# Agent attention: waits that guard the block-diagonal q and p buffers moved from the sync engine's spread DMAs to the scalar engine's producers

A Trainium2 kernel in raw Bass, reviewed for correctness before it was run.

## The reference

~~~python
import numpy as np
import jax
import jax.numpy as jnp
def _softmax(x, axis=-1):
    return jax.nn.softmax(x, axis=axis)
def _gelu(x):
    return jax.nn.gelu(x, approximate=True)
def _silu(x):
    return jax.nn.silu(x)
def _sigmoid(x):
    return jax.nn.sigmoid(x)
def _layernorm(x, axis=-1, eps=1e-05):
    m = jnp.mean(x, axis=axis, keepdims=True)
    v = jnp.var(x, axis=axis, keepdims=True)
    return (x - m) / jnp.sqrt(v + eps)
def _scatter_add(tgt, idx, src, axis=0):
    return tgt.at[idx].add(src)
def _segment_sum(src, seg, n):
    return jax.ops.segment_sum(src, seg, n)
kernel_name = 'mk_conv_attn_hybrid_d2_conv_nhwc512_r4_dab20a'
def setup_inputs(seed: int=0):
    np.random.seed(seed)
    _w = jnp.asarray
    def _rec_inputs():
        import jax
        import jax.numpy as jnp
        _gk = jax.random.key(seed)
        x = -0.000125 + 0.9999 * jax.random.normal(jax.random.fold_in(_gk, 1), (32, 16, 32, 128), jnp.float32)
        return x
    x = _rec_inputs()
    def _L0_conv_setup():
        import jax, jax.numpy as jnp
        import numpy as np
        EMB = 128
        HEADS = 8
        N_AGENTS = 16
        SAMPLES = 5
        B, T = (32, 32)
        NEG = -1000000000.0
        key = jax.random.key(seed)
        ks = jax.random.split(key, 12)
        s = 1.0 / np.sqrt(EMB)
        inp = {'x': jax.random.normal(ks[0], (B, N_AGENTS, T, EMB), jnp.float32), 'coalition': jax.random.permutation(ks[1], N_AGENTS).astype(jnp.int32), 'masks': jax.random.randint(ks[2], (SAMPLES, N_AGENTS, N_AGENTS), 0, 2, jnp.int32), 'agent_temporal_mask': jnp.ones((B, T), jnp.int32), 'emb_W': jax.random.normal(ks[3], (N_AGENTS, EMB), jnp.float32), 'Wq': jax.random.uniform(ks[4], (EMB, EMB), jnp.float32, -s, s), 'bq': jnp.zeros((EMB,), jnp.float32), 'Wk': jax.random.uniform(ks[5], (EMB, EMB), jnp.float32, -s, s), 'bk': jnp.zeros((EMB,), jnp.float32), 'Wv': jax.random.uniform(ks[6], (EMB, EMB), jnp.float32, -s, s), 'bv': jnp.zeros((EMB,), jnp.float32), 'Wo': jax.random.uniform(ks[7], (EMB, EMB), jnp.float32, -s, s), 'bo': jnp.zeros((EMB,), jnp.float32)}
        return inp
    _L0_conv_all = _L0_conv_setup()
    _L0_conv_in = {k: v for k, v in _L0_conv_all.items() if k in ('coalition', 'masks', 'agent_temporal_mask', 'emb_W', 'Wq', 'bq', 'Wk', 'bk', 'Wv', 'bv', 'Wo', 'bo')}
    del _L0_conv_all
    def _L1_attn_setup():
        import jax, jax.numpy as jnp
        import numpy as np
        EPS = 1e-06
        H = 8
        def _feature_map(t):
            return jax.nn.elu(t) + 1.0
        key = jax.random.key(seed)
        ks = jax.random.split(key, 4)
        B, L, C = (4, 4096, 128)
        scale = 1.0 / np.sqrt(C)
        x = jax.random.normal(ks[0], (B, L, C), dtype=jnp.float32)
        Wq = jax.random.normal(ks[1], (C, C), dtype=jnp.float32) * scale
        Wk = jax.random.normal(ks[2], (C, C), dtype=jnp.float32) * scale
        Wv = jax.random.normal(ks[3], (C, C), dtype=jnp.float32) * scale
        bq = jnp.zeros((C,), dtype=jnp.float32)
        bk = jnp.zeros((C,), dtype=jnp.float32)
        bv = jnp.zeros((C,), dtype=jnp.float32)
        return {'x': x, 'Wq': Wq, 'bq': bq, 'Wk': Wk, 'bk': bk, 'Wv': Wv, 'bv': bv}
    _L1_attn_all = _L1_attn_setup()
    _L1_attn_in = {k: v for k, v in _L1_attn_all.items() if k in ('Wq', 'bq', 'Wk', 'bk', 'Wv', 'bv')}
    del _L1_attn_all
    def _L1_ffn_setup():
        import jax, jax.numpy as jnp
        import numpy as np
        TOP_K = 2
        def quick_gelu(x):
            return x * jax.nn.sigmoid(1.702 * x)
        key = jax.random.key(seed)
        ks = jax.random.split(key, 6)
        B, S, H, I, E = (8, 1024, 128, 256, 8)
        s_h = 1.0 / np.sqrt(H).astype(np.float32)
        s_i = 1.0 / np.sqrt(I).astype(np.float32)
        return {'hidden_states': jax.random.normal(ks[0], (B, S, H), jnp.float32), 'router_w': jax.random.normal(ks[1], (H, E), jnp.float32) * s_h, 'router_b': jnp.zeros((E,), jnp.float32), 'gate_up_proj': jax.random.normal(ks[2], (E, H, 2 * I), jnp.float32) * s_h, 'gate_up_proj_bias': jnp.zeros((E, 2 * I), jnp.float32), 'down_proj': jax.random.normal(ks[3], (E, I, H), jnp.float32) * s_i, 'down_proj_bias': jnp.zeros((E, H), jnp.float32)}
    _L1_ffn_all = _L1_ffn_setup()
    _L1_ffn_in = {k: v for k, v in _L1_ffn_all.items() if k in ('router_w', 'router_b', 'gate_up_proj', 'gate_up_proj_bias', 'down_proj', 'down_proj_bias')}
    del _L1_ffn_all
    return {'x': x, 'L0_conv_coalition': _L0_conv_in['coalition'], 'L0_conv_masks': _L0_conv_in['masks'], 'L0_conv_agent_temporal_mask': _L0_conv_in['agent_temporal_mask'], 'L0_conv_emb_W': _L0_conv_in['emb_W'], 'L0_conv_Wq': _L0_conv_in['Wq'], 'L0_conv_bq': _L0_conv_in['bq'], 'L0_conv_Wk': _L0_conv_in['Wk'], 'L0_conv_bk': _L0_conv_in['bk'], 'L0_conv_Wv': _L0_conv_in['Wv'], 'L0_conv_bv': _L0_conv_in['bv'], 'L0_conv_Wo': _L0_conv_in['Wo'], 'L0_conv_bo': _L0_conv_in['bo'], 'L1_attn_Wq': _L1_attn_in['Wq'], 'L1_attn_bq': _L1_attn_in['bq'], 'L1_attn_Wk': _L1_attn_in['Wk'], 'L1_attn_bk': _L1_attn_in['bk'], 'L1_attn_Wv': _L1_attn_in['Wv'], 'L1_attn_bv': _L1_attn_in['bv'], 'L1_ffn_router_w': _L1_ffn_in['router_w'], 'L1_ffn_router_b': _L1_ffn_in['router_b'], 'L1_ffn_gate_up_proj': _L1_ffn_in['gate_up_proj'], 'L1_ffn_gate_up_proj_bias': _L1_ffn_in['gate_up_proj_bias'], 'L1_ffn_down_proj': _L1_ffn_in['down_proj'], 'L1_ffn_down_proj_bias': _L1_ffn_in['down_proj_bias']}
def reference(x, L0_conv_coalition, L0_conv_masks, L0_conv_agent_temporal_mask, L0_conv_emb_W, L0_conv_Wq, L0_conv_bq, L0_conv_Wk, L0_conv_bk, L0_conv_Wv, L0_conv_bv, L0_conv_Wo, L0_conv_bo, L1_attn_Wq, L1_attn_bq, L1_attn_Wk, L1_attn_bk, L1_attn_Wv, L1_attn_bv, L1_ffn_router_w, L1_ffn_router_b, L1_ffn_gate_up_proj, L1_ffn_gate_up_proj_bias, L1_ffn_down_proj, L1_ffn_down_proj_bias):
    import jax
    import jax.numpy as jnp
    def _L0_conv_ref(x, coalition, masks, agent_temporal_mask, emb_W, Wq, bq, Wk, bk, Wv, bv, Wo, bo):
        import jax, jax.numpy as jnp
        import numpy as np
        EMB = 128
        HEADS = 8
        N_AGENTS = 16
        SAMPLES = 5
        B, T = (32, 32)
        NEG = -1000000000.0
        b, n_a, t, e = x.shape
        hd = e // HEADS
        xi = jnp.transpose(x, (0, 2, 1, 3)).reshape(b * t, n_a, e)
        xi = xi + emb_W[coalition][None, :, :]
        def proj(W, bias):
            y = jnp.einsum('bae,ef->baf', xi, W) + bias
            return y.reshape(b * t, n_a, HEADS, hd).transpose(0, 2, 1, 3)
        q, k, v = (proj(Wq, bq), proj(Wk, bk), proj(Wv, bv))
        scores = jnp.einsum('bhqd,bhkd->bhqk', q, k) / jnp.sqrt(jnp.float32(hd))
        eye = jnp.eye(n_a, dtype=jnp.float32)
        m = masks.astype(jnp.float32) * (1.0 - eye) + eye
        masked = jnp.where(m[:, None, None, :, :] > 0, scores[None], NEG)
        attn = jax.nn.softmax(masked, axis=-1)
        out_h = jnp.einsum('sbhqk,bhkd->bhqd', attn, v) / SAMPLES
        out = out_h.transpose(0, 2, 1, 3).reshape(b * t, n_a, e)
        out = jnp.einsum('bae,ef->baf', out, Wo) + bo
        return out.reshape(b, t, n_a, e).transpose(0, 2, 1, 3)
    def _L1_attn_ref(x, Wq, bq, Wk, bk, Wv, bv):
        import jax, jax.numpy as jnp
        import numpy as np
        EPS = 1e-06
        H = 8
        def _feature_map(t):
            return jax.nn.elu(t) + 1.0
        B, L, C = x.shape
        D = C // H
        q = (x @ Wq + bq).reshape(B, L, H, D)
        k = (x @ Wk + bk).reshape(B, L, H, D)
        v = (x @ Wv + bv).reshape(B, L, H, D)
        Q = _feature_map(q)
        K = _feature_map(k)
        S = v.shape[1]
        v_scaled = v / S
        KV = jnp.einsum('nshd,nshv->nhdv', K, v_scaled)
        Z = 1.0 / (jnp.einsum('nlhd,nhd->nlh', Q, K.sum(axis=1)) + EPS)
        out = jnp.einsum('nlhd,nhdv,nlh->nlhv', Q, KV, Z) * S
        return out.reshape(B, L, C)
    def _L1_ffn_ref(hidden_states, router_w, router_b, gate_up_proj, gate_up_proj_bias, down_proj, down_proj_bias):
        import jax, jax.numpy as jnp
        import numpy as np
        TOP_K = 2
        def quick_gelu(x):
            return x * jax.nn.sigmoid(1.702 * x)
        B, S, H = hidden_states.shape
        E = router_b.shape[0]
        x = hidden_states.reshape(-1, H)
        T = x.shape[0]
        logits = x @ router_w + router_b
        top_w, sel = jax.lax.top_k(logits, TOP_K)
        top_w = jax.nn.softmax(top_w, axis=-1)
        tok_w = jnp.zeros((T, E), x.dtype).at[jnp.arange(T)[:, None], sel].add(top_w)
        def body(acc, params):
            Wgu, bgu, Wd, bd, w_e = params
            gu = x @ Wgu + bgu
            gate, up = jnp.split(gu, 2, axis=-1)
            act = (up + 1.0) * quick_gelu(gate)
            out = act @ Wd + bd
            return (acc + out * w_e[:, None], None)
        acc0 = jnp.zeros((T, H), x.dtype)
        acc, _ = jax.lax.scan(body, acc0, (gate_up_proj, gate_up_proj_bias, down_proj, down_proj_bias, tok_w.T))
        return acc.reshape(B, S, H)
    def _gn(v, G=32, eps=1e-05):
        B_, H_, W_, C_ = v.shape
        g = v.reshape(B_, H_, W_, G, C_ // G)
        m = jnp.mean(g, axis=(1, 2, 4), keepdims=True)
        s = jnp.var(g, axis=(1, 2, 4), keepdims=True)
        return ((g - m) / jnp.sqrt(s + eps)).reshape(v.shape)
    def _ln_c(v, eps=1e-06):
        m = jnp.mean(v, axis=-1, keepdims=True)
        s = jnp.var(v, axis=-1, keepdims=True)
        return (v - m) / jnp.sqrt(s + eps)
    def _ln_t(v, eps=1e-05):
        m = jnp.mean(v, axis=-1, keepdims=True)
        s = jnp.var(v, axis=-1, keepdims=True)
        return (v - m) / jnp.sqrt(s + eps)
    def _to_tokens(v):
        B_, H_, W_, C_ = v.shape
        return v.reshape(B_, H_ * W_, C_)
    def _from_tokens(t, like):
        return t.reshape(like.shape)
    x = x + _L0_conv_ref(_gn(x), L0_conv_coalition, L0_conv_masks, L0_conv_agent_temporal_mask, L0_conv_emb_W, L0_conv_Wq, L0_conv_bq, L0_conv_Wk, L0_conv_bk, L0_conv_Wv, L0_conv_bv, L0_conv_Wo, L0_conv_bo)
    t = _to_tokens(x)
    t = t + _L1_attn_ref(_ln_t(t), L1_attn_Wq, L1_attn_bq, L1_attn_Wk, L1_attn_bk, L1_attn_Wv, L1_attn_bv)
    t = t + _L1_ffn_ref(_ln_t(t), L1_ffn_router_w, L1_ffn_router_b, L1_ffn_gate_up_proj, L1_ffn_gate_up_proj_bias, L1_ffn_down_proj, L1_ffn_down_proj_bias)
    x = _from_tokens(t, x)
    return x
_drawn_inputs = setup_inputs
def setup_inputs(seed=0):
    import zlib
    import numpy as np
    out = dict(_drawn_inputs(seed))
    spreads = {'L0_conv_bq': (0.0, 0.1),
     'L0_conv_bk': (0.0, 0.8),
     'L0_conv_bv': (0.0, 0.1),
     'L0_conv_bo': (0.0, 0.1),
     'L1_attn_bq': (0.0, 0.509),
     'L1_attn_bk': (0.0, 0.672),
     'L1_attn_bv': (0.0, 0.1),
     'L1_ffn_router_b': (0.0, 0.1),
     'L1_ffn_gate_up_proj_bias': (0.0, 0.1),
     'L1_ffn_down_proj_bias': (0.0, 0.1)}
    factors = {}
    for name, (base, spread) in spreads.items():
        noise = np.random.default_rng([zlib.crc32(name.encode()), seed]).standard_normal(out[name].shape)
        drawn = base * np.exp(spread * noise) if base else spread * noise
        out[name] = jnp.asarray(drawn.astype(out[name].dtype))
    for name, factor in factors.items():
        out[name] = (out[name] * factor).astype(out[name].dtype)
    return out
~~~

## The kernel before

This version passed the check below.

Parts that the change does not touch are left out, as marked.

~~~python
from contextlib import ExitStack
import numpy as np
import concourse.bass as bass
from concourse import mybir
F32, F16, BF16, I32 = mybir.dt.float32, mybir.dt.float16, mybir.dt.bfloat16, mybir.dt.int32
ALU = mybir.AluOpType
ACT = mybir.ActivationFunctionType
AX = mybir.AxisListType
P = 128
B, A, T, C = 32, 16, 32, 128
H, HD = 8, 16
S = 5
TILES = A * T // P
TOK = A * T
PAIRS = B // 2
GROUP = 4
WS = 64.0
GN_EPS, LN_EPS, ATT_EPS = 1e-5, 1e-5, 1e-6
SPREAD = 16 * H
TABLE_STEP = 18
E, I = 8, 256
BLOCK = 256
REGION = B * TOK + BLOCK
BLOCKS = 2 * B * TOK // BLOCK + E
TURN = 8
TURNS = BLOCKS // TURN
NOW = TURN + 2
ROW = C + 4
LN_STEPS, ROUTE_STEPS, PLACE_STEPS = 7, 22, 15
NO_SLOT = 1e6
HALF = 64
CONST = {}
def _constants():
    parts, at = {0: [], 1: []}, [0, 0]
    def put(late, name, a):
        full = np.zeros((P, a.shape[1]), np.float32)
        full[: a.shape[0]] = a
        CONST[name] = (at[late], a.shape[1])
        at[late] += a.shape[1]
        parts[late].append(full)
    r = np.arange(P)
    put(0, "ident", np.eye(P))
    put(0, "block8", r[:, None] // HD == np.arange(H)[None, :])
    put(0, "group", (r[:, None] // 4 == r[None, :] // 4) / 8.0)
    put(0, "eye_qk", np.tile(np.eye(A), (S, 1)))
    put(1, "block_kv", (r[:, None] // HD == r[None, :] // HD) / float(TOK))
    put(1, "block_ks", (r[:, None] // HD == np.arange(H)[None, :]) / float(TOK))
    put(1, "before", (r[:, None] < r[None, :]) * 1.0)
    put(1, "rank_of", np.tile(float(E) - np.arange(E), (P, 8)))
    put(1, "region", np.tile(np.arange(E) * float(REGION), (P, 8)))
    put(1, "block_no", np.tile(np.arange(BLOCKS) * 1.0, (P, 1)))
    tok = np.arange(B)[None, :, None] * TOK + r[:, None, None] * TILES + np.arange(TILES)[None, None, :]
    put(1, "slot1", (2.0 * tok + 1).reshape(P, -1))
    return np.concatenate(parts[0], 1), np.concatenate(parts[1], 1)
EARLY, LATE = _constants()
class Named(dict):
    def __getattr__(self, name):
        return self[name]
def const(cst, name):
    at, n = CONST[name]
    return cst[:, at:at + n]
def need(eng, sem, count):
    if isinstance(count, int) and count <= 0:
        return
    eng.wait_ge(sem, count)
def most(count, top):
    return min(count, top) if isinstance(count, int) else count
def pipelined(eng, steps, depth, unroll, work):
    def body(m, n):
        for together in work:
            running = []
            for stage, f, *args in together if isinstance(together, list) else [together]:
                if not isinstance(m, int) or 0 <= m - stage < steps:
                    running.append(f(m - stage, (n - stage) % unroll, *args) or iter(()))
            while running:
                for one in running[:2]:
                    if next(one, "end") == "end":
                        running.remove(one)
    for m in range(depth):
        body(m, m)
    with eng.Fori(0, (steps - depth) // unroll) as turn:
        for n in range(depth, depth + unroll):
            body(unroll * turn + n, n)
    for m in range(steps, steps + depth - 1):
        body(m, m)
def agent_attention(nc, cst, resid, ones16, x, coalition, masks, emb_W, Wq, bq, Wk, bk, Wv, bv, Wo, bo, consts):
    with ExitStack() as ctx:
        def sb(name, shape, dt=F32):
            return ctx.enter_context(nc.sbuf_tensor(name, shape, dt))
        def sem(name):
            return ctx.enter_context(nc.semaphore(name))
        x_tok = x.rearrange("b a (tl j) c -> b (a tl) (j c)", j=TILES)
        arena = sb("arena", [P, 2 * 2 * 2 * TOK * H], F16)
        carved = [0]
        def carve(shape, dt=F32):
            n = int(np.prod(shape[1:])) * 2
            at = carved[0]
            carved[0] += n
            ap = arena[0:shape[0], at:at + n].bitcast(dt)
            if len(shape) == 3:
                ap = ap.rearrange("p (m n) -> p m n", m=shape[1])
            return ap
        ident, group, block8 = const(cst, "ident"), const(cst, "group"), const(cst, "block8")
        wstage = carve([P, 4, C])
        w_f = carve([P, 4, C])
        w_hl = sb("w_hl", [P, 2, 4, C], F16)
        bias0 = sb("bias0", [P, 4])
        bo_row = sb("bo_row", [1, C])
        brow = sb("brow", [1, C])
        bo_hl = sb("bo_hl", [64, TOK], F16)
        emb16 = sb("emb16", [A, C])
        embT = sb("embT", [P, A])
        coal = sb("coal", [A, 1], I32)
        shift = sb("shift", [P, B, A])
        gst6 = carve([P, B, 6])
        gsum = carve([P, 2, B])
        gmean = carve([P, 2, B])
        gtmp = carve([P, 2, B])
        half = carve([P, B])
        rstd = sb("rstd", [P, B])
        nmr = carve([P, B])
        mraw = carve([S * A, A], I32)
        mflt = carve([S * A, A])
        mrep = carve([S * A, H, A])
        mkq = carve([P, S, A])
        msum = sb("msum", [P, A, HALF])
        mspread = sb("mspread", [P, A // 2, P], BF16)
        bd = arena[:].rearrange("p (n u l m g) -> p n u l m g", n=2, u=2, l=2, m=P)
        bdq, bdp = bd[:, 0], bd[:, 1]
        xb = sb("xb", [P, 2, TOK])
        xi = sb("xi", [P, 2, TOK])
        xhl = sb("xhl", [P, 2, 2, TOK], F16)
        t32 = sb("t32", [P, 4, TOK])
        qhl = sb("qhl", [P, 2, 2, TOK], F16)
        khl = sb("khl", [P, 2, 2, TOK], F16)
        vhl = sb("vhl", [P, 6, 2, TOK], F16)
        sm = sb("sm", [P, 2, TOK])
        rmax = sb("rmax", [P, 2, T])
        pt = sb("pt", [P, 2, TOK])
        phl = sb("phl", [P, 2, 2, TOK], F16)
        recip = sb("recip", [P, A // 2, 2 * TILES * H])
        rparts = sb("rparts", [P, 3, A // 2, 2 * TILES * H], BF16)
        o32 = sb("o32", [P, 2, TOK])
        othl = sb("othl", [P, 2, 2, TOK], F16)
        ps = ctx.enter_context(nc.psum_tensor("ps", [P, 8, TOK], F32))
        bank_xy, bank_q, bank_k, bank_vo, bank_s, bank_t, bank_d = (ps[:, n, :] for n in range(7))
        s = Named({n: sem(n) for n in """
            consts_in weights_in masks_in coal_in emb_in r0_in r1_in r2_in r3_in r4_in r5_in r6_in r7_in x0_in x1_in zeros_set
            setup_v spread_done half_set setup_pe gT_psum gst_done gvar_done gsum_done gmean_psum rstd_done
            xT_psum xi_done xh_done xl_done q_psum k_psum v_psum q32_done qh_done ql_done k32_done kh_done
            kl_done v32_done vh_done vl_done q0_spread q1_spread p0_spread p1_spread s_psum rmax_done sm_done e_done et_psum et_done d_psum
            recip_done rh_done rest_done rm_done rl_done w_psum p_done ph_done pl_done
            o_psum o32_done ot_psum ot32_done oth_done
            otl_done y_psum x1_done out_done""".split()})
        x_in = [s.x0_in, s.x1_in]
        q_spread, p_spread = [s.q0_spread, s.q1_spread], [s.p0_spread, s.p1_spread]
        r_in = [s.r0_in, s.r1_in, s.r2_in, s.r3_in, s.r4_in, s.r5_in, s.r6_in, s.r7_in]
        block = ctx.enter_context(nc.Block())
        @block.sync
        def _(sp):
            sp.dma_start(cst[:], consts).then_inc(s.consts_in, 16)
            sp.dma_start(coal[:], coalition.rearrange("(a o) -> a o", o=1)).then_inc(s.coal_in, 16)
            sp.dma_start(mraw[:], masks.rearrange("s q k -> (s q) k")).then_inc(s.masks_in, 16)
            for n, w in enumerate((Wq, Wk, Wv, Wo)):
                sp.dma_start(wstage[:, n, :], w).then_inc(s.weights_in, 16)
            for n, v in enumerate((bq, bk, bv)):
                sp.dma_start(bias0[:, n:n + 1], v.rearrange("(c o) -> c o", o=1)).then_inc(s.weights_in, 16)
            sp.dma_start(bo_row[:], bo.rearrange("(o c) -> o c", o=1)).then_inc(s.weights_in, 16)
            for g, loaded in enumerate(r_in):
                part = slice(GROUP * g, GROUP * (g + 1))
                sp.dma_start(resid[:, part, :], x_tok[part].rearrange("b p c -> p b c")).then_inc(loaded, 16)
            sp.wait_ge(s.zeros_set, 2)
            def x_load(k, ring, u):
                need(sp, s.xT_psum, 2 * k + u - 1)
                sp.dma_start(xb[:, u, :], x_tok[2 * k + u]).then_inc(x_in[u], 16)
            def spread(dst, src, done):
                for h in range(H):
                    rows = slice(HD * h, HD * (h + 1))
                    sp.dma_start(dst[rows, :, rows].rearrange("p l q g -> p l (q g)"), src[rows]).then_inc(done, 16)
            def spread_q(k, ring, u):
                b = 2 * k + u
                need(sp, s.s_psum, b - 1)
                sp.wait_ge(s.qh_done, b + 1)
                sp.wait_ge(s.ql_done, b + 1)
                spread(bdq[:, u], qhl[:, u], q_spread[u])
            def spread_p(k, ring, u):
                d = 2 * k + u
                need(sp, s.o_psum, d - 1)
                sp.wait_ge(s.ph_done, d + 1)
                sp.wait_ge(s.pl_done, d + 1)
                spread(bdp[:, u], phl[:, u], p_spread[u])
            pipelined(sp, PAIRS, 4, 3, [
                (0, x_load, 0), (0, x_load, 1), (2, spread_p, 0), (0, spread_q, 0), (2, spread_p, 1), (0, spread_q, 1),
            ])
        @block.gpsimd
        def _(pool):
            g = nc.gpsimd
            g.memset(half[:], -0.5).then_inc(s.half_set, 1)
            g.memset(arena[:, carved[0]:], 0.0).then_inc(s.zeros_set, 1)
            pool.wait_ge(s.coal_in, 16)
            g.indirect_dma_start(emb16[:], None, emb_W, bass.IndirectOffsetOnAxis(ap=coal[:], axis=0)).then_inc(s.emb_in, 16)
            pool.wait_ge(s.half_set, 1)
            pool.wait_ge(s.gvar_done, 1)
            g.tensor_tensor(rstd[:], gtmp[:, 1, :], half[:], ALU.pow).then_inc(s.rstd_done, 1)
            def low(dst, full, high, full_done, high_done, done, n, free, freed):
                need(pool, full_done, n + 1)
                need(pool, high_done, n + 1)
                need(pool, free, freed)
                g.tensor_tensor(dst, full, high, ALU.subtract).then_inc(done, 1)
            def recip_rest(k, ring):
                need(pool, s.rh_done, k + 1)
                g.tensor_tensor(recip[:], recip[:], rparts[:, 0], ALU.subtract).then_inc(s.rest_done, 1)
            def recip_low(k, ring):
                need(pool, s.rm_done, k + 1)
                g.tensor_tensor(rparts[:, 2], recip[:], rparts[:, 1], ALU.subtract).then_inc(s.rl_done, 1)
            def xl(k, ring, u):
                b = 2 * k + u
                low(xhl[:, u, 1, :], xi[:, u, :], xhl[:, u, 0, :], s.xi_done, s.xh_done, s.xl_done, b, s.v_psum, b - 1)
            def pl(k, ring, u):
                d = 2 * k + u
                low(phl[:, u, 1, :], pt[:, u, :], phl[:, u, 0, :], s.p_done, s.ph_done, s.pl_done, d, p_spread[u], SPREAD * k)
            def ql_kl(k, ring, u):
                b = 2 * k + u
                low(qhl[:, u, 1, :], t32[:, 0, :], qhl[:, u, 0, :], s.q32_done, s.qh_done, s.ql_done, b, q_spread[u], SPREAD * k)
                low(khl[:, u, 1, :], t32[:, 1, :], khl[:, u, 0, :], s.k32_done, s.kh_done, s.kl_done, b, s.s_psum, b - 1)
            def vl(k, ring, u):
                b, slot = 2 * k + u, 2 * ring + u
                low(vhl[:, slot, 1, :], t32[:, 2, :], vhl[:, slot, 0, :], s.v32_done, s.vh_done, s.vl_done, b, s.o_psum, b - 5)
            def otl(k, ring, u):
                e = 2 * k + u
                low(othl[:, u, 1, :], t32[:, 3, :], othl[:, u, 0, :], s.ot32_done, s.oth_done, s.otl_done, e, s.y_psum, e - 1)
            pipelined(pool, PAIRS, 4, 3, [
                (0, xl, 0), (2, pl, 0), (0, xl, 1), (2, pl, 1), (0, ql_kl, 0), (3, otl, 0), (3, otl, 1), (0, vl, 0),
                (0, ql_kl, 1), (1, recip_rest), (1, recip_low), (0, vl, 1),
            ])
        @block.scalar
        def _(act):
            a = nc.scalar
            def xh(k, ring, u):
                b = 2 * k + u
                need(act, s.xi_done, b + 1)
                need(act, s.v_psum, b - 1)
                need(act, s.xl_done, b - 1)
                a.activation(xhl[:, u, 0, :], xi[:, u, :], ACT.Copy).then_inc(s.xh_done, 1)
            def recip_high(k, ring):
                need(act, s.recip_done, k + 1)
                a.activation(rparts[:, 0], recip[:], ACT.Copy).then_inc(s.rh_done, 1)
            def recip_middle(k, ring):
                need(act, s.rest_done, k + 1)
                a.activation(rparts[:, 1], recip[:], ACT.Copy).then_inc(s.rm_done, 1)
            def exp(k, ring, u):
                c = 2 * k + u
                need(act, s.sm_done, c + 1)
                a.activation(sm[:, u, :], sm[:, u, :], ACT.Exp, scale=HD ** -0.5).then_inc(s.e_done, 1)
            def ph(k, ring, u):
                d = 2 * k + u
                need(act, s.p_done, d + 1)
                need(act, p_spread[u], SPREAD * k)
                need(act, s.pl_done, d - 1)
                a.activation(phl[:, u, 0, :], pt[:, u, :], ACT.Copy).then_inc(s.ph_done, 1)
            def o(k, ring, u):
                e = 2 * k + u
                need(act, s.o_psum, e + 1)
                need(act, s.ot_psum, e - 1)
                a.activation(o32[:, u, :], bank_vo, ACT.Copy, scale=1.0 / S).then_inc(s.o32_done, 1)
            def et(k, ring, u):
                c = 2 * k + u
                need(act, s.et_psum, c + 1)
                need(act, s.ph_done, c - 1)
                need(act, s.pl_done, c - 1)
                a.activation(pt[:, u, :].rearrange("p (q g) -> p q g", q=A), bank_t.rearrange("p (g q) -> p q g", q=A), ACT.Copy).then_inc(s.et_done, 1)
            def project(bank, n, bias, psum, low_done, full_done, dst, high_done, b, free, freed):
                need(act, psum, b + 1)
                need(act, low_done, b)
                need(act, free, freed)
                if n == 0:
                    bank, low, dst = (ap.rearrange(order, a=A) for ap, order in ((bank, "p (t a) -> p a t"), (t32[:, n, :], "p (a t) -> p a t"), (dst, "p (a t) -> p a t")))
                    a.activation(low, bank, ACT.Identity, bias=bias, scale=1.0 / WS).then_inc(full_done, 1)
                    a.activation(dst, bank, ACT.Identity, bias=bias, scale=1.0 / WS).then_inc(high_done, 1)
                elif bias is None:
                    a.activation(t32[:, n, :], bank, ACT.Copy, scale=1.0 / WS).then_inc(full_done, 1)
                    a.activation(dst, bank, ACT.Copy, scale=1.0 / WS).then_inc(high_done, 1)
                else:
                    a.activation(t32[:, n, :], bank, ACT.Identity, bias=bias, scale=1.0 / WS).then_inc(full_done, 1)
                    a.activation(dst, bank, ACT.Identity, bias=bias, scale=1.0 / WS).then_inc(high_done, 1)
            def q_k(k, ring, u):
                b = 2 * k + u
                project(bank_q, 0, bias0[:, 0:1], s.q_psum, s.ql_done, s.q32_done, qhl[:, u, 0, :], s.qh_done, b,
                        q_spread[u], SPREAD * k)
                project(bank_k, 1, bias0[:, 1:2], s.k_psum, s.kl_done, s.k32_done, khl[:, u, 0, :], s.kh_done, b,
                        s.s_psum, b - 1)
            def v(k, ring, u):
                b, slot = 2 * k + u, 2 * ring + u
                project(bank_vo, 2, None, s.v_psum, s.vl_done, s.v32_done, vhl[:, slot, 0, :], s.vh_done, b,
                        s.o_psum, b - 5)
            def ot(k, ring, u):
                e = 2 * k + u
                need(act, s.ot_psum, e + 1)
                need(act, s.otl_done, e)
                need(act, s.y_psum, e - 1)
                src = bank_t.rearrange("p (t j q) -> p j q t", j=TILES, q=A)
                a.activation(t32[:, 3, :].rearrange("p (j q t) -> p j q t", j=TILES, q=A), src, ACT.Copy).then_inc(s.ot32_done, 1)
                a.activation(othl[:, u, 0, :].rearrange("p (j q t) -> p j q t", j=TILES, q=A), src, ACT.Copy).then_inc(s.oth_done, 1)
            act.wait_ge(s.weights_in, 16 * 8)
            pipelined(act, PAIRS, 4, 3, [
                (1, exp, 0), (3, o, 0), (0, xh, 0), (2, ph, 0), (0, xh, 1), (2, ph, 1), (1, et, 0), (1, exp, 1),
                (0, q_k, 0), (1, et, 1), (3, o, 1), (3, ot, 0), (3, ot, 1),
                (0, v, 0), (0, q_k, 1), (0, v, 1), (1, recip_high), (1, recip_middle),
            ])
        @block.tensor
        def _(pe):
            t = nc.tensor
            def first(g):
                pe.wait_ge(r_in[g], 16)
                for b in range(GROUP * g, GROUP * (g + 1)):
                    need(pe, s.gst_done, b - 3)
                    for j in range(TILES):
                        last = t.transpose(ps[:, b % 4, j * P:(j + 1) * P], resid[:, b, j * P:(j + 1) * P], ident)
                    last.then_inc(s.gT_psum, 1)
            pe.wait_ge(s.consts_in, 16)
            first(0)
            pe.wait_ge(s.setup_v, 4)
            t.matmul(ps[:, 4, 0:S * A], mrep[:], ident[0:S * A, 0:S * A], start=True, stop=True).then_inc(s.setup_pe, 1)
            pe.wait_ge(s.emb_in, 16)
            t.transpose(ps[:, 5, 0:A], emb16[:], ident[0:A, 0:A]).then_inc(s.setup_pe, 1)
            pe.wait_ge(s.weights_in, 16 * 8)
            t.matmul(ps[0:1, 6, 0:C], bias0[:, 2:3], wstage[:, 3, :], start=True, stop=True).then_inc(s.setup_pe, 1)
            for g in range(1, B // GROUP):
                first(g)
            pe.wait_ge(s.setup_v, TABLE_STEP)
            pe.wait_ge(s.gst_done, B)
            for q in range(A):
                last = t.transpose(ps[0:HALF, q // 4, (q % 4) * P:(q % 4 + 1) * P], msum[:, q, :], ident)
            last.then_inc(s.setup_pe, 1)
            pe.wait_ge(s.gsum_done, 1)
            t.matmul(ps[:, 7, 0:2 * B], group, gsum[:].rearrange("p n b -> p (n b)"), start=True, stop=True).then_inc(s.gmean_psum, 1)
            pe.wait_ge(s.spread_done, 1)
            def xT(k, ring, u):
                b = 2 * k + u
                need(pe, x_in[u], 16 * k + 16)
                need(pe, s.xi_done, b)
                need(pe, s.x1_done, b - 6 - u)
                for j in range(TILES):
                    last = t.transpose(bank_xy.rearrange("p (n j) -> p j n", j=TILES)[:, j, :], xb[:, u, j * P:(j + 1) * P], ident)
                last.then_inc(s.xT_psum, 1)
            def products(out, lhs, rhs, start=True, stop=True):
                t.matmul(out, lhs[0], rhs[0], start=start, stop=False)
                t.matmul(out, lhs[0], rhs[1], start=False, stop=False)
                return t.matmul(out, lhs[1], rhs[0], start=False, stop=stop)
            def qk(k, ring, u):
                c = 2 * k + u
                need(pe, q_spread[u], SPREAD * (k + 1))
                need(pe, s.kl_done, c + 1)
                need(pe, s.sm_done, c)
                for n in range(T):
                    last = products(bank_s[:, n * A:(n + 1) * A], [bdq[:, u, l, :, n] for l in range(2)],
                                    [khl[:, u, l, n * A:(n + 1) * A] for l in range(2)])
                last.then_inc(s.s_psum, 1)
            def q_k(k, ring, u):
                b = 2 * k + u
                need(pe, s.xl_done, b + 1)
                x2 = [xhl[:, u, l, :] for l in range(2)]
                need(pe, s.qh_done, b)
                products(bank_q, [w_hl[:, l, 0, :] for l in range(2)], x2).then_inc(s.q_psum, 1)
                need(pe, s.kh_done, b)
                products(bank_k, [w_hl[:, l, 1, :] for l in range(2)], x2).then_inc(s.k_psum, 1)
            def v(k, ring, u):
                b = 2 * k + u
                need(pe, s.vh_done, b)
                need(pe, s.o32_done, 2 * k - 4)
                for j in range(TILES):
                    last = products(bank_vo[:, j * P:(j + 1) * P], [xhl[:, u, l, j * P:(j + 1) * P] for l in range(2)],
                                    [w_hl[:, l, 2, :] for l in range(2)])
                last.then_inc(s.v_psum, 1)
            def et(k, ring, u):
                c = 2 * k + u
                need(pe, s.e_done, c + 1)
                need(pe, s.et_done, c)
                if u == 0:
                    need(pe, s.oth_done, c - 4)
                for j in range(TILES):
                    last = t.transpose(bank_t[:, j * P:(j + 1) * P], sm[:, u, j * P:(j + 1) * P], ident)
                last.then_inc(s.et_psum, 1)
            def sums(k, ring):
                need(pe, s.et_done, 2 * k + 2)
                need(pe, s.p_done, 2 * k)
                e4 = pt[:].rearrange("p u (q g) -> p q u g", q=A)
                for q in range(A):
                    lo = HALF * (q % 2)
                    dst = bank_d[lo:lo + HALF, (q // 2) * 64:(q // 2 + 1) * 64]
                    last = t.matmul(dst, msum[:, q, :], e4[:, q], start=True, stop=True)
                last.then_inc(s.d_psum, 1)
            def weights(k, ring):
                need(pe, s.rl_done, k + 1)
                need(pe, s.p_done, 2 * k)
                for q in range(A):
                    lo = HALF * (q % 2)
                    for part in range(3):
                        last = t.matmul(ps[:, 6 + q % 2, (q // 2) * 64:(q // 2 + 1) * 64], mspread[lo:lo + S * 8, q // 2, :],
                                        rparts[lo:lo + S * 8, part, q // 2, :], start=part == 0, stop=part == 2)
                last.then_inc(s.w_psum, 1)
            def pv(k, ring, u):
                e, slot = 2 * k + u, 2 * ring + u
                need(pe, p_spread[u], SPREAD * (k + 1))
                if u:
                    need(pe, s.o32_done, e)
                else:
                    need(pe, s.vh_done, most(e + 6, B))
                    need(pe, s.vl_done, e + 2)
                for j in range(TILES):
                    for h in range(H):
                        n = j * H + h
                        last = products(bank_vo[:, n * HD:(n + 1) * HD], [bdp[:, u, l, :, n] for l in range(2)],
                                        [vhl[:, slot, l, n * HD:(n + 1) * HD] for l in range(2)])
                last.then_inc(s.o_psum, 1)
            def ot(k, ring, u):
                e = 2 * k + u
                need(pe, s.o32_done, e + 1)
                need(pe, s.oth_done, e)
                if u == 0:
                    need(pe, s.et_done, most(e + 6, B))
                for j in range(TILES):
                    last = t.transpose(bank_t[:, j * P:(j + 1) * P], o32[:, u, j * P:(j + 1) * P], ident)
                last.then_inc(s.ot_psum, 1)
            def y(k, ring, u):
                e = 2 * k + u
                need(pe, s.otl_done, e + 1)
                need(pe, s.x1_done, e)
                if u == 0:
                    need(pe, s.xi_done, most(e + 8, B))
                t.matmul(bank_xy, ones16[0:64, :], bo_hl[:], start=True, stop=False)
                for j in range(TILES):
                    o = bank_xy[:, j * P:(j + 1) * P]
                    last = products(o, [othl[:, u, l, j * P:(j + 1) * P] for l in range(2)],
                                    [w_hl[:, l, 3, :] for l in range(2)], start=False, stop=j == TILES - 1)
                last.then_inc(s.y_psum, 1)
            pipelined(pe, PAIRS, 4, 3, [
                (1, qk, 0), (3, pv, 0), (0, xT, 0), (2, weights), (0, xT, 1), (1, qk, 1), (1, et, 0), (0, q_k, 0),
                (1, et, 1), (3, pv, 1), (3, ot, 0), (1, sums), (0, v, 0), (3, ot, 1), (0, q_k, 1), (3, y, 0),
                (0, v, 1), (3, y, 1),
            ])
        @block.vector
        def _(dve):
            v = nc.vector
            steps = [0]
            def step(ins):
                ins.then_inc(s.setup_v, 1)
                steps[0] += 1
                dve.wait_ge(s.setup_v, steps[0])
            dve.wait_ge(s.consts_in, 16)
            dve.wait_ge(s.masks_in, 16)
            step(v.memset(ones16[:], 1.0))
            step(v.tensor_scalar(mflt[:], mraw[:], 0.0, None, ALU.is_gt))
            step(v.tensor_tensor(mflt[:], mflt[:], const(cst, "eye_qk")[0:S * A, :], ALU.max))
            step(v.tensor_copy(mrep[:], mflt[:].rearrange("p (o k) -> p o k", o=1).to_broadcast([S * A, H, A])))
            step(v.memset(bo_hl[:], 0.0))
            dve.wait_ge(s.weights_in, 16 * 8)
            step(v.tensor_scalar(w_f[:], wstage[:], WS, None, ALU.mult))
            step(v.tensor_copy(w_hl[:, 0], w_f[:]))
            step(v.tensor_tensor(w_hl[:, 1], w_f[:], w_hl[:, 0], ALU.subtract))
            dve.wait_ge(s.setup_pe, 1)
            step(v.tensor_copy(mkq[:].rearrange("p s q -> p (s q)"), ps[:, 4, 0:S * A]))
            for n in range(8):
                step(v.tensor_scalar(msum[:, :, n * S:(n + 1) * S], mkq[:].rearrange("p s q -> p q s"),
                                     block8[:, n:n + 1], None, ALU.mult))
            step(v.tensor_copy(msum[:, :, 8 * S:HALF], msum[:, :, 0:HALF - 8 * S]))
            dve.wait_ge(s.setup_pe, 2)
            step(v.tensor_copy(embT[:], ps[:, 5, 0:A]))
            dve.wait_ge(s.setup_pe, 3)
            step(v.tensor_tensor(brow[:], ps[0:1, 6, 0:C], bo_row[:], ALU.add))
            step(v.tensor_scalar(brow[:], brow[:], WS, None, ALU.mult))
            row = brow[:].rearrange("p (o c) -> p o c", o=1).to_broadcast([1, TILES, C])
            hi, lo = (bo_hl[r:r + 1, :].rearrange("p (o c) -> p o c", o=TILES) for r in (0, 32))
# ... lines 474 to 512 left out
            def shifted(k, ring, u):
                c = 2 * k + u
                need(dve, s.s_psum, c + 1)
                s3 = bank_s.rearrange("p (t k) -> p t k", k=A)
                v.tensor_reduce(rmax[:, u, :], s3, AX.X, ALU.max).then_inc(s.rmax_done, 1)
# ... lines 518 to 559 left out
def token_mixer(nc, cst, resid, ones16, ident, late, ffn, rows_dram, Wq, bq, Wk, bk, Wv, bv, router_w, router_b,
# ... lines 561 to 563 left out
    with ExitStack() as ctx:
        def sb(name, shape, dt=F32):
            return ctx.enter_context(nc.sbuf_tensor(name, shape, dt))
# ... lines 567 to 603 left out
        ps = ctx.enter_context(nc.psum_tensor("m_ps", [P, 8, TOK], F32))
        bank_x, bank_q, banks_kv, bank_s, banks_o, bank_r = ps[:, 0], ps[:, 1], ps[:, 2:4], ps[:, 4], ps[:, 5:7], ps[:, 7]
        s = Named({n: ctx.enter_context(nc.semaphore("m_" + n)) for n in """
            small_in w1_in w2_in b_in set_v set_g wf_done wh_done wl_done bf_done b_zero bh_done bl_done
            stat1 stat2 pow1 pow2 norm1 xT xt_done q_psum kv_psum qe_done ke_done v_done qf_done kf_done
            s_psum kv_done o_psum mix_step add_done norm2 hi_done lo_done xT2 xt2_done lg_psum route ew_done
            rank_psum place_step place_done rows_out table late_in nobody_in""".split()})
        b1_row, b2_row = b1_hl[:].rearrange("p e i -> p (e i)"), b2_hl[:].rearrange("p e c -> p (e c)")
# ... lines 612 to 667 left out
        def _(act):
# ... lines 669 to 709 left out
            def k_v(k, ring, u):
# ... lines 711 to 715 left out
                a.activation(rf[:, 1, :].rearrange("p (j c) -> p j c", j=TILES), kv4[:, :, 0, :], ACT.Relu).then_inc(s.ke_done, 1)
                need(act, s.s_psum, b - 1)
                a.activation(vo[:, u, :, 0:C], kv4[:, :, 1, :], ACT.Copy).then_inc(s.v_done, 1)
            def xt2_(k, ring, u):
# ... lines 720 to 737 left out
        def _(pe):
# ... lines 739 to 765 left out
            def sums(k, ring, u):
# ... lines 767 to 770 left out
                for j in range(TILES):
                    last = t.matmul(bank_s[:, 0:C + 2], kf[:, u, j * P:(j + 1) * P], vo[:, u, j, :], start=j == 0, stop=j == TILES - 1)
                last.then_inc(s.s_psum, 1)
            def outs(k, ring, u):
                c = 2 * k + u
# ... lines 776 to 778 left out
                for j in range(TILES):
                    last = t.matmul(banks_o[:, j // 2, (j % 2) * 256:(j % 2) * 256 + C + H], qf[:, u, j * P:(j + 1) * P], kv[:, u, :],
                                    start=True, stop=True)
                last.then_inc(s.o_psum, 1)
            def xT2(k, ring, u):
                d = 2 * k + u
# ... lines 785 to 810 left out
        def _(dve):
# ... lines 812 to 873 left out
            def feature(k, ring, u):
                b = 2 * k + u
                need(dve, s.qe_done, 2 * b + 2)
                need(dve, s.o_psum, b - 1)
                v.scalar_tensor_tensor(qf[:, u, :], ef[:, 0, :], 1.0, rf[:, 0, :], ALU.min, ALU.add).then_inc(s.qf_done, 1)
                need(dve, s.ke_done, 2 * b + 2)
                need(dve, s.s_psum, b - 1)
                v.scalar_tensor_tensor(kf[:, u, :], ef[:, 1, :], 1.0, rf[:, 1, :], ALU.min, ALU.add).then_inc(s.kf_done, 1)
            def keys_values(k, ring, u):
                c = 2 * k + u
                need(dve, s.s_psum, c + 1)
                need(dve, s.o_psum, c - 1)
                v.tensor_tensor(kv[:, u, 0:C], bank_s[:, 0:C], const(cst, "block_kv"), ALU.mult)
                v.tensor_tensor(kv[:, u, C:C + H], bank_s[:, C:C + 1].to_broadcast([P, H]), const(cst, "block_ks"), ALU.mult).then_inc(s.kv_done, 1)
            def mixed(k, ring, u):
                c = 2 * k + u
                step = chain(dve, s.mix_step, 3 * c)
                need(dve, s.o_psum, c + 1)
                need(dve, s.add_done, c)
                o4 = banks_o.rearrange("p n (i c) -> p (n i) c", i=2)
# ... lines 894 to 995 left out
META_STEPS = 4
# ... lines 997 to 1008 left out
def experts(nc, ident, ffn, rows_dram, res_dram):
    w1_hl, b1_hl, w2_hl, b2_hl = ffn["w1_hl"], ffn["b1_hl"], ffn["w2_hl"], ffn["b2_hl"]
    with ExitStack() as ctx:
        def sb(name, shape, dt=F32):
            return ctx.enter_context(nc.sbuf_tensor(name, shape, dt))
# ... lines 1014 to 1026 left out
        ps = ctx.enter_context(nc.psum_tensor("e_ps", [P, 8, 2 * BLOCK], F32))
        s = Named({n: ctx.enter_context(nc.semaphore("e_" + n)) for n in """
# ... lines 1029 to 1164 left out
def combine(nc, resid, res_dram, out):
    out_tok = out.rearrange("b a (tl j) c -> b (a tl) (j c)", j=TILES)
    res_tok = res_dram.rearrange("(b p j n) c -> b p (j n c)", p=P, j=TILES, n=2)
    with ExitStack() as ctx:
        yb = ctx.enter_context(nc.sbuf_tensor("c_y", [P, 4, 2 * TOK], F32))
        s = Named({n: ctx.enter_context(nc.semaphore("c_" + n)) for n in
# ... lines 1171 to 1199 left out
def build(nc, t):
    rows_dram = nc.dram_tensor("rows", (E * REGION + BLOCK, ROW), F32, kind="Internal").ap()
    res_dram = nc.dram_tensor("results", (2 * B * TOK, C), F32, kind="Internal").ap()
    with ExitStack() as ctx:
        def sb(name, shape, dt=F32):
            return ctx.enter_context(nc.sbuf_tensor(name, shape, dt))
# ... lines 1206 to 1225 left out
_INS = """x L0_conv_coalition L0_conv_masks L0_conv_emb_W L0_conv_Wq L0_conv_bq L0_conv_Wk L0_conv_bk L0_conv_Wv L0_conv_bv
    L0_conv_Wo L0_conv_bo L1_attn_Wq L1_attn_bq L1_attn_Wk L1_attn_bk L1_attn_Wv L1_attn_bv L1_ffn_router_w L1_ffn_router_b
    L1_ffn_gate_up_proj L1_ffn_gate_up_proj_bias L1_ffn_down_proj L1_ffn_down_proj_bias""".split()
def kernel(**inputs):
# ... lines 1230 to 1233 left out
    for name, a in [(n, inputs[n]) for n in _INS] + [("early", EARLY), ("late", LATE)]:
        a = np.ascontiguousarray(a)
        arrays[f"in_{name}"] = a
        tensors[name] = nc.dram_tensor(f"in_{name}", a.shape, mybir.dt.from_np(a.dtype), kind="ExternalInput").ap()
    tensors["out"] = nc.dram_tensor("out_0", (B, A, T, C), F32, kind="ExternalOutput").ap()
# ... lines 1239 to 1241 left out
~~~

## The change

The sync engine issues eight block-diagonal spread DMAs per batch for q and eight for p and, before each group, stood through three waits. The change leaves only the wait on the low half (`ql_done`, `pl_done`), since the low half is computed after the high half and so implies it. The guards that `bdq` and `bdp` are no longer being read (`s_psum`, `o_psum`) move upstream to the scalar engine, ahead of the activations that write the high halves. They then reach the sync engine through the chain high half, low half, spread.

~~~diff
--- before.py
+++ after.py
@@ -178,16 +178,12 @@
                     rows = slice(HD * h, HD * (h + 1))
                     sp.dma_start(dst[rows, :, rows].rearrange("p l q g -> p l (q g)"), src[rows]).then_inc(done, 16)
             def spread_q(k, ring, u):
                 b = 2 * k + u
-                need(sp, s.s_psum, b - 1)
-                sp.wait_ge(s.qh_done, b + 1)
                 sp.wait_ge(s.ql_done, b + 1)
                 spread(bdq[:, u], qhl[:, u], q_spread[u])
             def spread_p(k, ring, u):
                 d = 2 * k + u
-                need(sp, s.o_psum, d - 1)
-                sp.wait_ge(s.ph_done, d + 1)
                 sp.wait_ge(s.pl_done, d + 1)
                 spread(bdp[:, u], phl[:, u], p_spread[u])
             pipelined(sp, PAIRS, 4, 3, [
                 (0, x_load, 0), (0, x_load, 1), (2, spread_p, 0), (0, spread_q, 0), (2, spread_p, 1), (0, spread_q, 1),
@@ -255,8 +251,9 @@
             def ph(k, ring, u):
                 d = 2 * k + u
                 need(act, s.p_done, d + 1)
                 need(act, p_spread[u], SPREAD * k)
+                need(act, s.o_psum, d - 1)
                 need(act, s.pl_done, d - 1)
                 a.activation(phl[:, u, 0, :], pt[:, u, :], ACT.Copy).then_inc(s.ph_done, 1)
             def o(k, ring, u):
                 e = 2 * k + u
@@ -284,8 +281,9 @@
                     a.activation(t32[:, n, :], bank, ACT.Identity, bias=bias, scale=1.0 / WS).then_inc(full_done, 1)
                     a.activation(dst, bank, ACT.Identity, bias=bias, scale=1.0 / WS).then_inc(high_done, 1)
             def q_k(k, ring, u):
                 b = 2 * k + u
+                need(act, s.s_psum, b - 1)
                 project(bank_q, 0, bias0[:, 0:1], s.q_psum, s.ql_done, s.q32_done, qhl[:, u, 0, :], s.qh_done, b,
                         q_spread[u], SPREAD * k)
                 project(bank_k, 1, bias0[:, 1:2], s.k_psum, s.kl_done, s.k32_done, khl[:, u, 0, :], s.kh_done, b,
                         s.s_psum, b - 1)
~~~

## The check

The check is the build for the chip, then a run in the instruction-level simulator with its race detector on. The run must end, and the outputs must be finite and agree with the reference within bounds. The ways it can end:

A. it passes
B. a data race: two accesses to the same memory (SBUF, PSUM or DRAM) that nothing orders, a PSUM bank conflict among them
C. a semaphore race: a wait that different increments can meet, or an increment or clear that is not ordered with a wait and can change what the wait sees
D. deadlock or hang: instructions wait on each other for ever, whether the build finds the cycle, the simulator stops, or the run times out
E. NaN or inf turns up in an output or on the way
F. wrong values: finite, but they differ from the reference by more than the check allows
G. a read of memory that was never written or still holds another tile's data, or an access out of bounds
H. the build refuses the kernel: no space, an operand or instruction that the hardware rules do not allow, or a check of the builder such as low-precision accumulation
I. the chip stops the program with an error

## The review, before the run

**Does the shorter wait on SP still order the data?** `spread_q(b)` now waits only for `ql_done >= b+1`. Pool's `low(...)` for q waits for `s.q32_done` and `s.qh_done` at `b+1` before it increments `ql_done`, so the high half is covered. ACT's `q_k` now waits `need(act, s.s_psum, b - 1)` before writing the high half. The matmuls of batch b-2 that read `bdq[:, u]` are therefore ordered before the spread. The same chain holds for p: `o_psum >= d-1`, then `ph_done`, then `pl_done`, then `spread_p`. No race was found on `bdq`, `bdp`, `qhl` or `phl`.

**Counts on the DMA semaphores.** Each spread is 8 DMAs of 16, which is `SPREAD = 128`. The next spread on the same u cannot be issued early, because `ql` and `pl` wait `SPREAD * k` on the same semaphore. This is safe.

**New ACT wait in `q_k`.** At trip m, `q_k` u=0 needs `s_psum >= 2m-1` and u=1 needs `2m`. ACT runs `(1, exp, 1)` before `(0, q_k, 0)`. That `exp` needs `sm_done >= 2m`, whose producer `shifted` works from `s_psum`. `project` for k already had the same wait a few instructions later. This is safe.

**New ACT wait in `ph`, u=0.** At trip m, d = 2m-4, so it needs `o_psum >= 2m-5`, which is `pv` of e = 2m-6. ACT's `(3, o, 0)` already waited for this count earlier in the same trip. This is safe.

**New ACT wait in `ph`, u=1.** This place deserves the least trust. Here d = 2m-3, so the wait is `o_psum >= 2m-4`, which is `pv` of e = 2m-5. That is `(3, pv, 1)` of the same trip m. The queues run strictly in list order, because no entry of either `work` list is a nested list.

- ACT: `(1, exp, 0), (3, o, 0), (0, xh, 0), (2, ph, 0), (0, xh, 1), (2, ph, 1), (1, et, 0), (1, exp, 1)`.
- PE: `... (1, et, 0), (0, q_k, 0), (1, et, 1), (3, pv, 1)`.

PE's `(1, et, 1)` has c = 2m-1. It waits `need(pe, s.e_done, c + 1)`, so `e_done >= 2m`, and `need(pe, s.et_done, c)`, so `et_done >= 2m-1`. Both come from ACT's `(1, exp, 1)` and `(1, et, 0)` of trip m, which stand behind `(2, ph, 1)`.

With numbers at m=3, the last prologue trip:
- ACT reaches `ph(1, ·, 1)` with d=3 and waits for `o_psum >= 2`.
- `pv` is stage 3, so this is its first trip. PE has done `pv(0, ·, 0)` and `o_psum` is 1.
- PE then runs `et` for c=4 and `q_k` for b=6. Their inputs come from ACT's `exp` for c=4 and `xh` for b=6, both already issued.
- PE reaches `et` for c=5 and waits for `e_done >= 6`. ACT has issued `exp` for c=0 to 4, so `e_done` is 5.
- The sixth `exp` is behind the blocked `ph`, and the second `pv` is behind the blocked `et`.

No other instruction increments `s.o_psum` or `s.e_done`; the `o_psum` in `token_mixer` is its own semaphore, named with "m_". So the wait closes a cycle between ACT and PE. Before the change the same count was waited for on SP, and ACT could go on to `et` and `exp` meanwhile.

**Earlier trips.** For m=2, `ph` has d=0 and d=1, so the counts are -1 and 0 and `need` returns without a wait. Nothing stalls before m=3.

**Numerics, shapes, space.** The arithmetic, layouts and allocations are unchanged. Outputs are never reached.

Chances: A 3, B 2, C 1, D 92, E 0, F 1, G 0, H 1, I 0.

Forecast: D

## The result

The version deadlocked.

~~~text
DeadlockException: Deadlock detected!
simulate(): machine quiescent with 5 timeline(s) still parked — deadlock:
  core 0 I-1035: parked on SemWait { wait: SyncWait { sync_type: semaphore, id: 162, ant_name: Some("o_psum"), wait_mode: sem_ge_imm, wait_value: Some(2), wait_reg: None }, receive_overhead_ns: 4 }
  core 0 I-168: parked on SemWait { wait: SyncWait { sync_type: semaphore, id: 135, ant_name: Some("ql_done"), wait_mode: sem_ge_imm, wait_value: Some(7), wait_reg: None }, receive_overhead_ns: 0 }
  core 0 I-2748: parked on SemWait { wait: SyncWait { sync_type: semaphore, id: 149, ant_name: Some("e_done"), wait_mode: sem_ge_imm, wait_value: Some(6), wait_reg: None }, receive_overhead_ns: 12 }
  core 0 I-552: parked on SemWait { wait: SyncWait { sync_type: semaphore, id: 160, ant_name: Some("ph_done"), wait_mode: sem_ge_imm, wait_value: Some(4), wait_reg: None }, receive_overhead_ns: 8 }
  core 0 I-6079: parked on SemWait { wait: SyncWait { sync_type: semaphore, id: 152, ant_name: Some("d_psum"), wait_mode: sem_ge_imm, wait_value: Some(3), wait_reg: None }, receive_overhead_ns: 11 }
  Core 0: PE waits for ACT, ACT waits for PE.
  The program has branches, so an instruction said to be still to come may never run.
  Core 0: PE is stuck at I-2748 (EventSemaphore, just before kernel.py:380): e_done (Sem149) is 5 and must be >= 6. ACT I-1042 (Activation, kernel.py:250) would add 1, but comes 4 instructions after I-1035, where ACT is stuck; 8 more instructions would add to it.
  Core 0: ACT is stuck at I-1035 (EventSemaphore, just before kernel.py:257): o_psum (Sem162) is 1 and must be >= 2. PE I-2850 (Matmult, kernel.py:347) would add 1, but comes 101 instructions after I-2748, where PE is stuck; 12 more instructions would add to it.
  Core 0: PL is stuck at I-552 (EventSemaphore, just before kernel.py:205): ph_done (Sem160) is 3 and must be >= 4. ACT I-1036 (Activation, kernel.py:257) would add 1, but comes 1 instruction after I-1035, where ACT is stuck; 10 more instructions would add to it.
  Core 0: DVE is stuck at I-6079 (EventSemaphore, just before kernel.py:528): d_psum (Sem152) is 2 and must be >= 3. PE I-2874 (Matmult, kernel.py:389) would add 1, but comes 123 instructions after I-2748, where PE is stuck; 4 more instructions would add to it.
  Core 0: SP is stuck at I-168 (DMACopy, kernel.py:179): ql_done (Sem135) is 6 and must be >= 7. PL I-557 (TensorTensor, kernel.py:205) would add 1, but comes 3 instructions after I-552, where PL is stuck; 7 more instructions would add to it.
~~~

## The repair

A later version passed the same check. Against the failing version:

~~~diff
--- before.py
+++ after.py
@@ -246,19 +246,18 @@
                 a.activation(rparts[:, 1], recip[:], ACT.Copy).then_inc(s.rm_done, 1)
             def exp(k, ring, u):
                 c = 2 * k + u
                 need(act, s.sm_done, c + 1)
                 a.activation(sm[:, u, :], sm[:, u, :], ACT.Exp, scale=HD ** -0.5).then_inc(s.e_done, 1)
             def ph(k, ring, u):
                 d = 2 * k + u
                 need(act, s.p_done, d + 1)
                 need(act, p_spread[u], SPREAD * k)
-                need(act, s.o_psum, d - 1)
                 need(act, s.pl_done, d - 1)
                 a.activation(phl[:, u, 0, :], pt[:, u, :], ACT.Copy).then_inc(s.ph_done, 1)
             def o(k, ring, u):
                 e = 2 * k + u
                 need(act, s.o_psum, e + 1)
                 need(act, s.ot_psum, e - 1)
                 a.activation(o32[:, u, :], bank_vo, ACT.Copy, scale=1.0 / S).then_inc(s.o32_done, 1)
             def et(k, ring, u):
                 c = 2 * k + u
@@ -276,19 +275,18 @@
                     a.activation(dst, bank, ACT.Identity, bias=bias, scale=1.0 / WS).then_inc(high_done, 1)
                 elif bias is None:
                     a.activation(t32[:, n, :], bank, ACT.Copy, scale=1.0 / WS).then_inc(full_done, 1)
                     a.activation(dst, bank, ACT.Copy, scale=1.0 / WS).then_inc(high_done, 1)
                 else:
                     a.activation(t32[:, n, :], bank, ACT.Identity, bias=bias, scale=1.0 / WS).then_inc(full_done, 1)
                     a.activation(dst, bank, ACT.Identity, bias=bias, scale=1.0 / WS).then_inc(high_done, 1)
             def q_k(k, ring, u):
                 b = 2 * k + u
-                need(act, s.s_psum, b - 1)
                 project(bank_q, 0, bias0[:, 0:1], s.q_psum, s.ql_done, s.q32_done, qhl[:, u, 0, :], s.qh_done, b,
                         q_spread[u], SPREAD * k)
                 project(bank_k, 1, bias0[:, 1:2], s.k_psum, s.kl_done, s.k32_done, khl[:, u, 0, :], s.kh_done, b,
                         s.s_psum, b - 1)
             def v(k, ring, u):
                 b, slot = 2 * k + u, 2 * ring + u
                 project(bank_vo, 2, None, s.v_psum, s.vl_done, s.v32_done, vhl[:, slot, 0, :], s.vh_done, b,
                         s.o_psum, b - 5)
             def ot(k, ring, u):
@@ -427,20 +425,20 @@
                 if u == 0:
                     need(pe, s.xi_done, most(e + 8, B))
                 t.matmul(bank_xy, ones16[0:64, :], bo_hl[:], start=True, stop=False)
                 for j in range(TILES):
                     o = bank_xy[:, j * P:(j + 1) * P]
                     last = products(o, [othl[:, u, l, j * P:(j + 1) * P] for l in range(2)],
                                     [w_hl[:, l, 3, :] for l in range(2)], start=False, stop=j == TILES - 1)
                 last.then_inc(s.y_psum, 1)
             pipelined(pe, PAIRS, 4, 3, [
-                (1, qk, 0), (3, pv, 0), (0, xT, 0), (2, weights), (0, xT, 1), (1, qk, 1), (1, et, 0), (0, q_k, 0),
-                (1, et, 1), (3, pv, 1), (3, ot, 0), (1, sums), (0, v, 0), (3, ot, 1), (0, q_k, 1), (3, y, 0),
+                (1, qk, 0), (3, pv, 0), (0, xT, 0), (3, pv, 1), (2, weights), (0, xT, 1), (1, qk, 1), (1, et, 0), (0, q_k, 0),
+                (1, et, 1), (3, ot, 0), (1, sums), (0, v, 0), (3, ot, 1), (0, q_k, 1), (3, y, 0),
                 (0, v, 1), (3, y, 1),
             ])
         @block.vector
         def _(dve):
             v = nc.vector
             steps = [0]
             def step(ins):
                 ins.then_inc(s.setup_v, 1)
                 steps[0] += 1
~~~

## Which parts matter

Each of these was run through the same check:

- only the part of the repair at lines 255 to 255 (from `need(act, s.o_psum, d - 1)`) of the failing version: failed with a data race ("RaceCondition: Single-core race (core 0) / WRITE(arena) without proper synchronization with prior op READ(arena) which is PE instruction #1120, but this WRITE is only synchronized with PE instructions through #1111. The current op is SDMA packets on HWDGE queue of SP (qSPDynamicHW) engines 0,1,2,3,4,5,6,7,8,9,10,11,12,13,14,15 (#107 on engine 0). / Prior Instruction I-2744 :  PE Matmult out=[dt.float32@ps_set+1536:[[4096, 128], [1, 16]]] in=[dt.float16@vhl_set+1536:[[6144, 128], [1, 16]], dt.float16@arena_set+24576:[[32768, 128], [32, 128]]] start_tensor")
- only the part of the repair at lines 285 to 285 (from `need(act, s.s_psum, b - 1)`) of the failing version: deadlocked, as before
- only the part of the repair at lines 436 to 437 (from `(1, qk, 0), (3, pv, 0), (0, xT, 0), (2, weights), (0, xT, 1), (1, qk, `) of the failing version: passed the check

## Why

**The fault.** The change took `need(sp, s.o_psum, d - 1)` out of SP's `spread_p` and put `need(act, s.o_psum, d - 1)` into ACT's `ph`. The count is the same, but the waiter is now ACT, and ACT has work queued behind that wait which PE needs before it can supply the count.

Code order on ACT within a trip is `(2, ph, 1), (1, et, 0), (1, exp, 1)`. Code order on PE is `(1, et, 0), (0, q_k, 0), (1, et, 1), (3, pv, 1)`.

In trip m, `ph` with u=1 has d = 2m-3 and waits for `o_psum >= 2m-4`. The last of those increments is the `pv` of e = 2m-5, which is PE's `(3, pv, 1)` of the same trip. It stands behind `(1, et, 1)`, which has c = 2m-1 and waits for `e_done >= 2m`. That increment is ACT's `(1, exp, 1)`, behind the blocked `ph`.

The `o_psum` counts in `ph` are 0 or negative up to m=2, so `need` emits nothing for them. At m=3 the two waits are `o_psum >= 2` on ACT and `e_done >= 6` on PE. The tool reports those two waits, with `o_psum` at 1 and `e_done` at 5, and "PE waits for ACT, ACT waits for PE."

The other three engines follow from this:
- Pool waits for `ph_done >= 4`, the `pl` of d=3.
- SP waits for `ql_done >= 7`, the low half of b=6, which Pool reaches after that `pl`.
- DVE waits for `d_psum >= 3`, which `sums` gives after `et` and `pv` on PE.

**What removes it.** The move of `(3, pv, 1)` in PE's list, to just after `(0, xT, 0)`, passed alone with both ACT waits kept. There `pv` u=1 comes before `et` u=1. It needs `o32_done >= e`, supplied by ACT's `(3, o, 0)`, which precedes `ph`, and a p spread issued one trip earlier. The cycle is gone and every guard remains, so this is a cure.

Deleting `need(act, s.o_psum, d - 1)` alone ended in a data race. The READ named there is at `arena_set+24576`. With 32768 elements per partition laid out as n, u, l, m, g, that is 16384 + 8192: `bdp` with u=1. The WRITE is an SP DMA. In the old PE order, that wait was what kept `spread_p` off the block that `pv` still reads.

Deleting `need(act, s.s_psum, b - 1)` alone deadlocked as before, so the deadlock does not need that line. It also adds no order: `project` waits for `q_psum >= b + 1`, and PE issues both `qk` calls of a trip before that trip's `q_k`.

The repair drops both ACT waits and still passed. With `pv` u=1 moved, both `pv` calls precede `(2, weights)` on PE. The likely order is `weights`, then p, then `ph`, `pl` and the spread. The code that waits on `w_psum` and increments `p_done` is left out above, so that link is inferred.

**Not settled.** Two variants were not run: the PE move with only the `o_psum` wait dropped, and a return of that wait to SP in the old PE order.

## On a chip

It would hang a chip too: ACT and PE would each stand at a wait whose increment is queued behind the other's wait, and the run would end in a timeout. This rests on the code and on the Trainium skill's "Debugging Trainium Hangs", which lists unsatisfiable semaphore waits as a cause; its "TensorE: Matmul & The Clock Gate" says PE pulls only weight loads ahead while matmuls stay in program order, so reordering would not break the cycle.

## The review in hindsight

The review was right in letter, place and counts. The deciding step was to turn the u=1 wait in `ph` into a producer: "`o_psum >= 2m-4`, which is `pv` of e = 2m-5. That is `(3, pv, 1)` of the same trip m." It then set the two `work` lists side by side and looked at what stands in front of that `pv` on PE and behind that `ph` on ACT.

Its numbers for m=3, `o_psum` 1 against 2 and `e_done` 5 against 6, are the ones in the tool's message.

It also separated u=0, where ACT's `(3, o, 0)` had already waited for the same count, from u=1, where no earlier ACT wait covered it. Checking only the u=0 half of the pair would have hidden the cycle.

Its finding of no race on `bdp` was tested only up to the deadlock in this version; the run with both ACT waits kept and `pv` moved passed. The run with the `o_psum` wait deleted did race, so in the old PE order the chain the review relied on was needed. No real flaw shows.

## What to carry to other kernels

When a semaphore wait moves from one engine's queue to another's, list what stands behind it in the new queue and what stands before the awaited increment on its producer. If the producer must first wait for something in the new tail, the two engines lock, even though the count is unchanged. Work it out for each half of an unrolled pair, starting at the first trip where the count is positive. Deleting the blocking wait is no cure while it is what orders a buffer's reuse; here that deletion alone turned the deadlock into a data race, while reordering the producer's list passed.
